# A change to a kernel

A Trainium2 kernel in raw Bass. Each change is traced through the code before it is run; then its result is given, and at the end why.

## The inputs

From the reference program:

~~~python
kernel_name = 'mk_perceiver_d2_seqx_r8_75a08e'
~~~

The reference program's inputs, by name, type and shape:

~~~text
x: float32 [8, 32, 256]
ctx_2048: float32 [8, 512, 256]
mask_BxS2_bk0: bool [8, 512]
L0_xattn_ln_w: float32 [256]
L0_xattn_ln_b: float32 [256]
L0_xattn_wq: float32 [2048, 256]
L0_xattn_wq_scale: float32 []
L0_xattn_q_in_scale: float32 [256]
L0_xattn_wqx: float32 [2048, 256]
L0_xattn_wqx_scale: float32 []
L0_xattn_qx_in_scale: float32 [256]
L0_xattn_wk: float32 [1024, 256]
L0_xattn_wk_scale: float32 []
L0_xattn_k_in_scale: float32 [256]
L0_xattn_wv: float32 [1024, 256]
L0_xattn_wv_scale: float32 []
L0_xattn_v_in_scale: float32 [256]
L0_xattn_w_kv_x: float32 [2048, 256]
L0_xattn_qln_w: float32 [128]
L0_xattn_qln_b: float32 [128]
L0_xattn_kln_w: float32 [128]
L0_xattn_kln_b: float32 [128]
L0_xattn_qxln_w: float32 [128]
L0_xattn_qxln_b: float32 [128]
L0_xattn_kxln_w: float32 [128]
L0_xattn_kxln_b: float32 [128]
L0_xattn_wproj: float32 [256, 4096]
L0_xattn_proj_w_scale: float32 []
L0_xattn_proj_in_scale: float32 []
L0_xattn_proj_smooth: float32 [4096]
L0_attn_Wxproj: float32 [129, 256]
L0_attn_Winproj: float32 [64, 256]
L0_attn_Woutproj: float32 [256, 64]
L0_attn_conv_w: float32 [256, 1, 4]
L0_attn_conv_b: float32 [256]
L0_attn_A_log: float32 [64]
L0_attn_D: float32 [256]
L0_ffn_Wr: float32 [256, 8]
L0_ffn_Wg: float32 [8, 256, 256]
L0_ffn_Wu: float32 [8, 256, 256]
L0_ffn_Wd: float32 [8, 256, 256]
L1_attn_Wq: float32 [256, 256]
L1_attn_Wk: float32 [256, 64]
L1_attn_Wv: float32 [256, 64]
L1_attn_Wo: float32 [256, 256]
L1_ffn_lut: float32 [16]
L1_ffn_gate_idx: int32 [688, 256]
L1_ffn_up_idx: int32 [688, 256]
L1_ffn_down_idx: int32 [256, 688]
~~~

## The kernel

This version passes the check below. Parts that the changes do not touch are left out, as marked.

~~~python
from contextlib import ExitStack
import concourse.bass as bass
from concourse import mybir
fp32 = mybir.dt.float32
fp32r = mybir.dt.float32r
bf16 = mybir.dt.bfloat16
u16 = mybir.dt.uint16
u8 = mybir.dt.uint8
i32 = mybir.dt.int32
ALU = mybir.AluOpType
ACT = mybir.ActivationFunctionType
AX = mybir.AxisListType.X
DS = bass.DynSlice
B, S, C, NK = 8, 32, 256, 512
T = B * S
TT, CT, KT = T // 128, C // 128, NK // 128
G, HPG, D = 8, 2, 128
NH = G * HPG
# ... lines 19 to 22 left out
SSM = 64
NE = 8
INTER, IPAD = 688, 768
IT = IPAD // 128
LUTN = 16
# ... lines 28 to 97 left out
def build(nc, io, out):
    ctx = ExitStack()
    with ctx:
# ... lines 101 to 103 left out
        def tensor(name, dtype):
            with ExitStack() as stack:
                if at[name]:
                    stack.enter_context(nc.sbuf_tensor(f"below_{name}_{dtype}", [128, at[name]], fp32))
                return stack.enter_context(nc.sbuf_tensor(f"{name}_{dtype}", [128, size[name]], dtype))
# ... lines 109 to 113 left out
        def sem(name):
            return ctx.enter_context(nc.semaphore(name))
# ... lines 116 to 128 left out
        def bank(n, *dims):
            v = PS[:, n * 512:(n + 1) * 512]
            if len(dims) == 2:
                return v[:, 0:dims[0] * dims[1]].rearrange("p (a b) -> p a b", a=dims[0])
            if len(dims) == 3:
                return v[:, 0:dims[0] * dims[1] * dims[2]].rearrange("p (a b c) -> p a b c", a=dims[0], b=dims[1])
            return v
# ... lines 136 to 149 left out
        st, mv = small(NH, 6), small(NH, 2)
        var, rs0, rs, nt = small(32), small(32), small(32), small(32)
# ... lines 152 to 169 left out
        h, hT = buf("h", TT, C), buf("hT", CT, T)
# ... lines 171 to 175 left out
        ln_var, ln_rstd, ln_done = sem("ln_var"), sem("ln_rstd"), sem("ln_done")
# ... lines 177 to 224 left out
        def stats(dve, step, n, srcs, k):
            for i, src in enumerate(srcs):
                last = nc.vector.bn_stats(st[:, i, :], src)
            step(last)
            for i in range(n):
                last = nc.vector.bn_aggr(mv[:, i, :], st[:, i, :])
            last.then_inc(ln_var, 1)
            dve.wait_ge(ln_rstd, k + 1)
        def act_rstd(act, step, n, k, src=None, scale=1.0):
# ... lines 234 to 293 left out
        def keep_clock(n, nb):
            for _ in range(n):
                nc.tensor.matmul(bank(nb), busy[:, 0:128], busy, start=True, stop=True)
        def loop_pe(pe, turn, mix_core, scores_core):
            def step(b, k, pair=None, prev=True, more=True, late_pair=None, scored=False):
                if not scored:
                    scores(b, k)
                if prev:
                    mix(b - 1, 1 - k, 0)
                maxima(b)
                if prev and more:
                    mix(b - 1, 1 - k, 1)
                    total(b - 1)
                    spread(b)
                elif prev:
                    mix(b - 1, 1 - k, 1, range(2))
                    spread(b)
                    mix(b - 1, 1 - k, 1, range(2, KT))
                    total(b - 1)
                else:
                    spread(b)
                if pair is not None:
                    values(pair, 0)
                    values(pair, 1)
                if late_pair is not None:
                    keys(b + 1, 1 - k, range(2))
                    values(late_pair, 0)
                    values(late_pair, 1)
                    keys(b + 1, 1 - k, range(2, KT))
                elif more:
                    keys(b + 1, 1 - k)
            def scores(b, k, tiles=range(KT)):
# ... lines 326 to 329 left out
                for t in tiles:
# ... lines 331 to 341 left out
                    lo = A_lo[:, b, :, :] if isinstance(b, int) else A_lo[:, DS(b, 1), :, :].rearrange(
                        "p o c m -> p (o c) m")
                    product(score_bank(b, t), k, t, A_hi, lo).then_inc(st_full, 1)
            def keys(b, k, tiles=range(KT)):
# ... lines 346 to 398 left out
            def project_core(parts):
                pe.wait_ge(ring_read["act"], reads("act", RING_AT["mix4"] + 4))
                o = bank(6, TT, C)
                for part in parts:
                    pe.wait_ge(wpc_split, part + 1)
                    pe.wait_ge(catc_ready, part + 1)
                    for i in range(4 * part, 4 * part + 4):
                        for j in range(TT):
                            cat = catc[:, i, j * 128:j * 128 + 128]
                            nc.tensor.matmul(o[:, j, :], cat, wpc_hi[:, i, :], start=i == 0 and j == 0, stop=False,
                                             skip_group_check=True)
                            last = nc.tensor.matmul(o[:, j, :], cat, wpc_lo[:, i, :], start=False, stop=i == NH - 1,
                                                    skip_group_check=True)
# ... lines 412 to 474 left out
            pe.wait_ge(sq_ready, 8 * B)
# ... lines 476 to 489 left out
        def split_A(act, b):
            if b:
                act.wait_ge(st_full, 4 * b)
            nc.scalar.activation(A_hi, A[:, b, :, :], ACT.Copy).then_inc(A_hi_ready, 1)
        def loop_act(act, self_step, read_queries, core_exponentials, smooth):
            def split_context(b, k):
                act.wait_ge(ld_ctxT[k], 8 * (b - k) + 16)
                nc.scalar.activation(ctx_hi[k], ctxT[k], ACT.Copy).then_inc(ctx_hi_ready, 1)
# ... lines 498 to 516 left out
            def step(b, k, prev=True, more=True, next_context=True):
                if b == 0:
                    squares(1, 1, 0)
                if more:
                    split_A(act, b + 1)
                if b:
                    for m in range(3):
                        leaf(act, b - 1, m)
                if prev and more:
                    inverse(b - 1)
                if next_context:
                    split_context(b + 2, k)
                if more:
                    for t in range(1 if b == 0 else 0, KT):
                        squares(b + 1, 1 - k, t)
                    key_rstd(b + 1, 1 - k)
                exponentials(b, k)
                if prev and not more:
                    inverse(b - 1)
# ... lines 536 to 568 left out
            nc.scalar.activation(nt[:, 31:32], nt[:, 0:1], ACT.Copy).then_inc(loop_over, 1)
        LUT_STEPS = 6
        def leaf(act, k, m):
            if k == 0:
                act.wait_ge(bits_ready, m + 1)
            elif k == 1:
                act.wait_ge(lut_term, m + 1)
            else:
                act.wait_ge(lut_added[m], 16 * (k - 1))
            nc.scalar.activation(lutt[:, m, :], low_bit[:, m, :], ACT.Identity, scale=lut_gap[:, k:k + 1],
                                 bias=col("lut", 2 * k)).then_inc(lut_leaf, 1)
        def term(dve, k, m):
            dve.wait_ge(lut_leaf, 3 * k + m + 1)
            nc.vector.scalar_tensor_tensor(lutt[:, m, :] if k else lutw[:, m, :], idx[:, m, :], float(2 * k),
                                           lutt[:, m, :], ALU.is_equal, ALU.mult).then_inc(lut_term, 1)
# ... lines 584 to 587 left out
        def loop_pool(pool, self_step):
            pool.wait_ge(proj_full, 6)
            for m in range(3):
                pool.dma_start(idx[:, m, :], io["idx"][:, m, :]).then_inc(ld_idx[m], 16)
# ... lines 592 to 598 left out
            nc.gpsimd.memset(nt[:, 30:31], 0.0).then_inc(loop_over, 1)
        def lo_of_A(dve, b):
            dve.wait_ge(A_hi_ready, b + 1)
            nc.vector.tensor_tensor(A_lo[:, b, :, :], A[:, b, :, :], A_hi, ALU.subtract).then_inc(A_split, 1)
        def lo_of_context(dve, b, k):
            dve.wait_ge(ctx_hi_ready, b + 1)
            nc.vector.tensor_tensor(ctx_lo[k], ctxT[k], ctx_hi[k], ALU.subtract).then_inc(ctx_split, 1)
# ... lines 606 to 612 left out
        def loop_dve(dve, self_step, quantize_core):
# ... lines 614 to 629 left out
            def split_weights():
                for i in range(4):
                    dve.wait_ge(wpx_hi_ready, i + 1)
                    nc.vector.tensor_tensor(wpx_lo[:, 4 * i:4 * i + 4, :], wpx[:, 4 * i:4 * i + 4, :],
                                            wpx_hi[:, 4 * i:4 * i + 4, :], ALU.subtract).then_inc(wpx_split, 1)
            def step(b, k, pair=None, next_context=True, late_pair=None):
                score_tiles(b, k)
                if b == 1:
                    add_core()
                    low_bits(dve, self_step, 2)
                    even_part(2)
                    lo_of_context(dve, 2, 0)
                    dve.wait_ge(bits_ready, 3)
                if b > 1:
                    lo_of_A(dve, b + 1)
                sums(b - 1, 1 - k)
                maxima(b)
                if b == 1:
                    lo_of_A(dve, 2)
                term(dve, b - 1, 0)
                shift(b, k)
                normalise(b - 1, 1 - k)
                if pair is not None:
                    read_values(pair, 0)
                    quantize_values(pair, 0)
                if next_context:
                    lo_of_context(dve, b + 2, k)
                if b == 4:
                    split_weights()
                term(dve, b - 1, 1)
                if pair is not None:
                    read_values(pair, 1)
                    quantize_values(pair, 1)
                term(dve, b - 1, 2)
                if late_pair is not None:
                    for hf in range(2):
                        read_values(late_pair, hf)
                        quantize_values(late_pair, hf)
                key_scale(b + 1, 1 - k)
            def low_of_core_weights(i):
                dve.wait_ge(wpc_hi_ready, i + 1)
                nc.vector.tensor_tensor(wpc_lo[:, 4 * i:4 * i + 4, :], wpc[:, 4 * i:4 * i + 4, :],
                                        wpc_hi[:, 4 * i:4 * i + 4, :], ALU.subtract).then_inc(wpc_split, 1)
# ... lines 673 to 712 left out
            def maxima(b):
# ... lines 714 to 716 left out
                nc.vector.tensor_tensor(mshift, mbeta, offset[:, b, :], ALU.subtract).then_inc(m_ready, 1)
# ... lines 718 to 753 left out
            nc.vector.memset(nt[:, 29:30], 0.0).then_inc(v_read, 1)
# ... lines 755 to 769 left out
            def quantize_heads(b, nb, heads):
# ... lines 771 to 780 left out
                nc.vector.tensor_tensor(catx[:, heads, b * S:(b + 1) * S], y.rearrange("p (a q) -> p a q", a=n),
                                        m.rearrange("p (a q) -> p a q", a=n), ALU.subtract).then_inc(catx_ready, 1)
# ... lines 783 to 800 left out
            nc.vector.memset(nt[:, 29:30], 0.0).then_inc(loop_over, 1)
        keysT_all, keys_all = buf("keysT", CT, B, NK), buf("keys", B, KT, C)
        o_ = [0]
        def ssm(*dims):
# ... lines 805 to 810 left out
        w_ssm, w_ssmo = buf("ssmw", CT, 4 * SSM), buf("ssmw", C, skip=4 * CT * SSM)[0:SSM, :]
        hpad, xc = buf("hpad", CT, B, S + 3), ssm(CT, T)
        diagD, diag_tap = buf("mask", CT, 128), buf("mask", 4, 128, skip=CT * 128)
        sx, sy, sz, su, sa = (ssm(T)[0:SSM, :] for _ in range(5))
        wr = buf("ssmw", CT, NE, skip=4 * CT * SSM + C)
        assert o_[0] <= 2 * 2 * CT * T, o_
        wgu = [buf(name, 2, CT * C, skip=2 * k * CT * C) for name in ("gu_a", "gu_b") for k in range(2)]
        wdn = buf("down", NE, CT * C)
        wgu_lo = [buf(name, 2, CT * C, skip=2 * k * CT * C, dtype=fp32r) for name in ("gu_a", "gu_b") for k in range(2)]
        wgu_hi = [buf("gu_hi", 2, CT * C, skip=2 * k * CT * C, dtype=fp32r) for k in range(2)]
        hT_hi, hT_lo = buf("hT_hi", CT, T, dtype=fp32r), buf("hT_lo", CT, T, dtype=fp32r)
        hT_hi_ready, hT_split, gu_hi_ready, gu_split = (sem(n) for n in (
# ... lines 823 to 832 left out
        def rot(*dims):
# ... lines 834 to 847 left out
        sgf, hm = buf("ffn", IT, T), buf("ffn", IT, T, skip=IT * T)
        ld_w = {n: sem("ld_" + n) for n in ("ssm", "keysT", "keys", "mask", "rot")}
        ld_e, ld_down = [sem(f"ld_experts{n}") for n in range(4)], sem("ld_down")
        first_ready, x_ready, turned, hT_ready, taps_ready, hpad_zero, padded, conv_full, conv_copied = (sem(n) for n in (
            "first_ready", "x_ready", "turned", "hT_ready", "taps_ready", "hpad_zero", "padded", "conv_full", "conv_copied"))
        ssm_p, conv_ready, ssm_x, soft_in, soft_out, decay, hm_ready, ssm_out_full = (sem(n) for n in (
            "ssm_p", "conv_ready", "ssm_x", "soft_in", "soft_out", "decay", "hm_ready", "ssm_out_full"))
        route_full, gap_ready, gap_tanh, gu_full, silu_ready, act_ready, down_full, moe_added = (sem(n) for n in (
            "route_full", "gap_ready", "gap_tanh", "gu_full", "silu_ready", "act_ready", "down_full", "moe_added"))
        mask_ready, sc_full, sc_shift, sc_exp, pt_full, pt_ready, read_full = (sem(n) for n in (
            "mask_ready", "sc_full", "sc_shift", "sc_exp", "pt_full", "pt_ready", "read_full"))
        qkv_full, rot_ready, v_ready, rsc_full, rsc_shift, rsc_exp, rp_ready, rmix_full, oT_ready, wo_full = (
            sem(n) for n in ("qkv_full", "rot_ready", "v_ready", "rsc_full", "rsc_shift", "rsc_exp", "rp_ready",
                             "rmix_full", "oT_ready", "wo_full"))
# ... lines 862 to 888 stand in the diff
            for j in range(TT):
                for b4 in range(4):
                    sp.dma_start(mask_raw[32 * b4:32 * b4 + 32, j, :],
                                 io["mask"][4 * j + b4:4 * j + b4 + 1, :].broadcast_to([32, NK // 4])).then_inc(ld_w["mask"], 16)
            sp.wait_ge(proj_out, 2)
            for b in range(B):
# ... lines 895 to 904 stand in the diff
            sp.dma_start(wv_r, io["wv_rot"]).then_inc(ld_w["rot"], 16)
            sp.dma_start(wo_r, io["wo_rot"]).then_inc(ld_w["rot"], 16)
            for j in range(TT):
                sp.wait_ge(x_ready, XC["ffn"] + j)
                sp.dma_start(out[:, j, :], x[:, j, :]).then_inc(stored, 16)
            sp.wait_ge(stored, 16 * TT)
        def tail_pe(pe):
            def turn_half(k, j):
                pe.wait_ge(ln_done, 2 * k + j)
                for c in range(CT):
                    last = nc.tensor.transpose(bank(TURNED[k, j], CT, 128)[:, c, :], h[:, j, c * 128:c * 128 + 128], ident)
                last.then_inc(turned, 1)
            def half(j):
                return slice(j * 128, j * 128 + 128)
# ... lines 919 to 930 left out
            pe.wait_ge(ld_w["ssm"], 48)
# ... lines 932 to 935 left out
            turn_half(1, 1)
            project_half(bank(2), 0, 0)
            pe.wait_ge(hT_ready, 1)
# ... lines 939 to 943 left out
            nc.tensor.matmul(bank(0)[0:SSM, 0:T], w_ssm[:, 0, 3 * SSM:4 * SSM], xc[:, 0, :], start=True, stop=False)
            pe.wait_ge(conv_copied, 1)
            nc.tensor.matmul(bank(0)[0:SSM, 0:T], w_ssm[:, 1, 3 * SSM:4 * SSM], xc[:, 1, :], start=False, stop=True)\
                .then_inc(ssm_x, 1)
            for c in range(CT):
# ... lines 949 to 998 stand in the diff
                k = n % 2
                pe.wait_ge(act_ready, n + 1)
                if n > 1:
                    pe.wait_ge(moe_added, n)
                o = bank(4 + k, TT, C)
                for j in halves:
                    for m in range(CT):
# ... lines 1006 to 1026 stand in the diff
                    for b in range(4 * j, 4 * j + 4):
                        q0 = 32 * (b % 4)
                        last = nc.tensor.matmul(bank(SCORED[j])[q0:q0 + 32, :], hT[:, c, b * S:b * S + S], keysT_all[:, c, b, :],
                                                start=c == 0, stop=c == CT - 1, skip_group_check=True)
                last.then_inc(sc_full, 1)
            def turn_probs(j):
                pe.wait_ge(sc_exp, j + 1)
                for t in range(KT):
                    last = nc.tensor.transpose(bank(PROBED[j], KT, 128)[:, t, :], pr[:, j, t * 128:t * 128 + 128], ident)
                last.then_inc(pt_full, 1)
            def read_mix(j):
                pe.wait_ge(pt_ready_act, j + 1)
                for t in range(KT):
                    for b in range(4 * j, 4 * j + 4):
                        q0 = 32 * (b % 4)
                        last = nc.tensor.matmul(bank(READ[j])[q0:q0 + 32, 0:C], pT[:, j, t * 128 + q0:t * 128 + q0 + 32],
                                                keys_all[:, b, t, :], start=t == 0, stop=t == KT - 1,
# ... lines 1044 to 1061 stand in the diff
                t = slice(128 * j, 128 * j + 128)
                pe.wait_ge(hT_ready, 6 + j)
                for a in range(2):
                    for c in range(CT):
                        last = nc.tensor.matmul(bank(KEYED[j], 4, 128)[:, a, :], wk_r[:, a * CT + c, :], hT[:, c, t],
                                                start=c == 0, stop=c == CT - 1)
                last.then_inc(qkv_full, 1)
                for a in range(4):
                    for c in range(CT):
                        last = nc.tensor.matmul(bank(ASKED[j], 4, 128)[:, a, :], wq_r[:, c, a * 128:(a + 1) * 128],
                                                hT[:, c, t], start=c == 0, stop=c == CT - 1)
                last.then_inc(qkv_full, 1)
                for c in range(CT):
                    last = nc.tensor.matmul(bank(VALUED[j])[:, 0:256], hT[:, c, t], wv_r[:, c, :],
# ... lines 1076 to 1108 left out
            pe.wait_ge(ld_w["rot"], 64)
# ... lines 1110 to 1131 left out
            def ffn_down(j, p):
                i0, i1 = FFN_PARTS[p]
                pe.wait_ge(ffn_ready, 2 * j + p + 1)
                for i in range(i0, i1):
                    last = nc.tensor.matmul(bank(SUMMED[j])[:, 0:C], hm[:, i, j * 128:j * 128 + 128],
                                            lutw[:, 2, i * C:(i + 1) * C], start=i == 0, stop=i == IT - 1,
                                            skip_group_check=True)
# ... lines 1139 to 1142 left out
            for m in range(2):
                pe.wait_ge(lut_added[m], 16 * (LUTN // 2 - 1))
            pe.wait_ge(hT_ready, 8)
# ... lines 1146 to 1150 left out
            pe.wait_ge(lut_added[2], 16 * (LUTN // 2 - 1))
# ... lines 1152 to 1154 left out
            pe.wait_ge(hT_ready, 9)
# ... lines 1156 to 1161 left out
        def tail_act(act, step):
            act.wait_ge(st_full, 32)
            for c in range(CT):
                nc.scalar.activation(diagD[:, c, :], ident, ACT.Copy, scale=col("ssm_d", c))
            for k in range(4):
                last = nc.scalar.activation(diag_tap[:, k, :], ident, ACT.Copy, scale=col("conv_w", 4 + k))
# ... lines 1168 to 1171 left out
            nc.scalar.activation(hpad[:, :, 0:4, 3:S + 3], bank(TURNED[1, 0], CT, 4, S), ACT.Copy).then_inc(padded, 1)
            step(nc.scalar.activation(negA[0:SSM, :], col("a_log")[0:SSM, :], ACT.Exp))
            step(nc.scalar.activation(negA[0:SSM, :], negA[0:SSM, :], ACT.Copy, scale=-1.0))
            act.wait_ge(ssm_p, 1)
            step(nc.scalar.activation(sy, bank(3)[0:SSM, 0:T], ACT.Abs))
            step(nc.scalar.activation(sy, sy, ACT.Exp, scale=-1.0))
            nc.scalar.activation(sy, sy, ACT.Ln, bias=ones[0:SSM, 0:1]).then_inc(soft_out, 1)
            act.wait_ge(conv_full, 1)
            nc.scalar.activation(xc[:, 1, :], bank(4)[:, 0:T], ACT.Identity, bias=col("conv_b", 1)).then_inc(conv_copied, 1)
            act.wait_ge(soft_in, 1)
# ... lines 1182 to 1193 stand in the diff
                act.wait_ge(hT_ready, 2 + j)
                nc.scalar.activation(hT_hi[:, :, t], hT[:, :, t], ACT.Copy).then_inc(hT_hi_ready, 1)
            def silu(n):
# ... lines 1197 to 1213 stand in the diff
                nc.scalar.activation(pr[:, j, :], pr[:, j, :], ACT.Exp, scale=-1.0, bias=amax[:, j:j + 1],
                                     accum_out=asum[:, j:j + 1]).then_inc(sc_exp, 1)
            def copy_probs(j):
                act.wait_ge(pt_full, j + 1)
                nc.scalar.activation(pT[:, j, :], bank(PROBED[j]), ACT.Copy).then_inc(pt_ready_act, 1)
            def copy_values(j):
                act.wait_ge(qkv_full, 3 * j + 3)
                nc.scalar.activation(vr[:, j, :], bank(VALUED[j])[:, 0:256], ACT.Copy).then_inc(v_ready, 1)
# ... lines 1222 to 1240 left out
            def ffn_silus(j, p):
                t = slice(128 * j, 128 * j + 128)
                i0, i1 = FFN_PARTS[p]
# ... lines 1244 to 1251 left out
        def tail_pool(pool, step):
            def deviations_of(n, halves):
                pool.wait_ge(ln_var, n + 1)
                step(nc.gpsimd.tensor_scalar(var[:, halves], mv[:, halves, 1], EPS, None, ALU.add))
                nc.gpsimd.tensor_tensor(rs[:, halves], var[:, halves], minus_half[:, halves], ALU.pow).then_inc(ln_rstd, 1)
            step(nc.gpsimd.memset(minus_half, -0.5))
# ... lines 1258 to 1264 stand in the diff
            step(nc.gpsimd.tensor_copy(mask, mask_u8))
            nc.gpsimd.tensor_scalar(negm, mask, -1.0, 1e30 * C ** 0.5, ALU.add, ALU.mult).then_inc(mask_ready, 1)
# ... lines 1267 to 1280 stand in the diff
            def first_normal(j):
                dve.wait_ge(ln_rstd, 7 + j)
                nc.vector.tensor_scalar(h[:, j, :], x[:, j, :], mv[:, j, 0:1], rs[:, j:j + 1], ALU.subtract, ALU.mult)\
                    .then_inc(ln_done, 1)
            def pad_second_half():
                dve.wait_ge(turned, 2)
                nc.vector.tensor_copy(hpad[:, :, 4:8, 3:S + 3], bank(TURNED[1, 1], CT, 4, S)).then_inc(hT_ready, 1)
            def read_turned(j):
                dve.wait_ge(turned, 3 + j)
                nc.vector.tensor_copy(hT[:, :, j * 128:j * 128 + 128], bank(TURNED[2, j], CT, 128)).then_inc(hT_ready, 1)
# ... lines 1291 to 1295 left out
            nc.vector.scalar_tensor_tensor(x[:, 1, :], bank(1)[:, 0:C], pscale, x[:, 1, :], ALU.mult, ALU.add)\
                .then_inc(x_ready, 1)
            dve.wait_ge(x_ready, XC["proj"])
# ... lines 1299 to 1305 left out
            dve.wait_ge(hT_ready, 1)
            xcv = xc[:, 0, :].rearrange("p (b s) -> p b s", b=B)
# ... lines 1308 to 1320 left out
            step(nc.vector.tensor_tensor(su, su, bank(0)[0:SSM, 0:T], ALU.mult))
            dve.wait_ge(decay, 1)
            step(nc.vector.tensor_tensor_scan(sy, sa, su, 0.0, ALU.mult, ALU.add))
            dve.wait_ge(ssm_p, 3)
# ... lines 1325 to 1342 stand in the diff
                dve.wait_ge(route_full, 1)
                iota = const("iota")[:, 0:NE].unsqueeze(1).broadcast_to([128, TT, NE])
                step(nc.vector.tensor_scalar(iota8, iota, float(NE), None, ALU.add))
                step(nc.vector.tensor_copy(logit, bank(7, TT, NE)))
            def route_best(k):
                step(nc.vector.tensor_reduce(top[:, k, :], logit, AX, ALU.max))
                step(nc.vector.tensor_tensor(eq, logit, over(top[:, k, :]), ALU.is_equal))
                step(nc.vector.scalar_tensor_tensor(cand, eq, -float(NE), iota8, ALU.mult, ALU.add))
                step(nc.vector.tensor_reduce(best[:, k, :], cand, AX, ALU.min))
                step(nc.vector.tensor_tensor(oh[k], cand, over(best[:, k, :]), ALU.is_equal))
                if k == 0:
                    step(nc.vector.scalar_tensor_tensor(logit, oh[k], -3.0e38, logit, ALU.mult, ALU.add))
                else:
                    nc.vector.tensor_tensor(gate2[:, 1, :], top[:, 1, :], top[:, 0, :], ALU.subtract).then_inc(gap_ready, 1)
            def route_weights():
# ... lines 1358 to 1361 left out
                step(nc.vector.tensor_tensor(mixt, oh[1], over(prob[:, 1, :]), ALU.mult))
                nc.vector.tensor_tensor(mixw, mixw, mixt, ALU.add).then_inc(moe_added, 1)
            def activate(n):
                k, t = n % 2, tokens(ITEMS[n][1])
# ... lines 1366 to 1372 stand in the diff
                e, halves = ITEMS[n]
                k = n % 2
                dve.wait_ge(down_full, n + 1)
                dve.wait_ge(moe_added, n + 1)
                o = bank(4 + k, TT, C)
                for j in halves:
                    last = nc.vector.scalar_tensor_tensor(x[:, j, :], o[:, j, :], mixw[:, j, e:e + 1], x[:, j, :],
# ... lines 1380 to 1390 stand in the diff
                dve.wait_ge(turned, 2 * k - 1 + j)
                nc.vector.tensor_copy(hT[:, :, 128 * j:128 * j + 128], bank(TURNED[k, j], CT, 128)).then_inc(hT_ready, 1)
# ... lines 1393 to 1430 stand in the diff
                                               ALU.min, amax[:, j:j + 1]).then_inc(sc_shift, 1)
            def read_weights(j):
                dve.wait_ge(sc_exp, j + 1)
                step(nc.vector.reciprocal(asum[:, j:j + 1], asum[:, j:j + 1]))
                step(nc.vector.tensor_tensor(asum[:, j:j + 1], asum[:, j:j + 1], attends[:, j:j + 1], ALU.mult))
            def add_read(j):
                dve.wait_ge(read_full, j + 1)
# ... lines 1438 to 1443 stand in the diff
            add_read(0)
            half_stats(4, 0)
            read_weights(1)
            half_normal(4, 0)
            read_half(4, 0)
            add_read(1)
            half_stats(4, 1)
            half_normal(4, 1)
            def rotate_keys(j):
                t = slice(128 * j, 128 * j + 128)
# ... lines 1454 to 1459 left out
            def rotate_queries(j):
                t = slice(128 * j, 128 * j + 128)
# ... lines 1462 to 1465 left out
            def rotary_shift(j):
# ... lines 1467 to 1471 left out
                nc.vector.tensor_tensor(rs_[:, m, :], rs_[:, m, :], amax[:, m].unsqueeze(2).broadcast_to([128, 16, 32]),
                                        ALU.subtract).then_inc(rsc_shift, 1)
# ... lines 1474 to 1483 left out
            def add_rotary(j):
                dve.wait_ge(wo_full, j + 1)
                nc.vector.tensor_tensor(x[:, j, :], x[:, j, :], bank(PROJECTED[j])[:, 0:C], ALU.add).then_inc(x_ready, 1)
# ... lines 1487 to 1517 left out
            for j in range(TT):
                dve.wait_ge(ffn_out, j + 1)
                nc.vector.tensor_tensor(x[:, j, :], x[:, j, :], bank(SUMMED[j])[:, 0:C], ALU.add).then_inc(x_ready, 1)
        block = ctx.enter_context(nc.Block())
        @block.sync
        def _(sp):
            sp.dma_start(x, io["x"]).then_inc(ld_x, 16)
            sp.dma_start(vec, io["vectors"]).then_inc(ld_vec, 16)
            sp.dma_start(consts, io["consts"]).then_inc(ld_const, 16)
            sp.dma_start(wkn[:, 0:1024], io["wk_nat"][:, 0:1024]).then_inc(ld_wkn, 16)
            sp.dma_start(wkn[:, 1024:2048], io["wk_nat"][:, 1024:2048]).then_inc(ld_wkn_end, 16)
            sp.dma_start(wch[0][:, :, 0:512], io["chunks"][0][:, :, 0:512]).then_inc(ld_begin, 16)
            sp.dma_start(wch[0][:, :, 512:1024], io["chunks"][0][:, :, 512:1024]).then_inc(ld_chunk[0], 16)
            sp.dma_start(wch[1], io["chunks"][1]).then_inc(ld_chunk[1], 16)
            sp.dma_start(wkT, io["wkT"]).then_inc(ld_wkT, 16)
            for n in range(2, NCH):
                sp.wait_ge(proj_full, 4 * (n - 1))
                sp.dma_start(wch[n % 2], io["chunks"][n]).then_inc(ld_chunk[n % 2], 16)
                if n == 3:
                    for b in range(2):
                        sp.dma_start(ctxT[b], io["ctxT"][b]).then_inc(ld_ctxT[b], 16)
                        sp.dma_start(keysr[b], io["ctx"][b]).then_inc(ld_ctx[b], 16)
                    sp.dma_start(wvT, io["wvT"]).then_inc(ld_wvT, 16)
            sp.wait_ge(ring_full, RING_AT["scores3"] + 1)
            sp.dma_start(wpc, io["wproj"][:, 0:NH, :]).then_inc(ld_wpc, 16)
            def load_ctxT(b, k):
                sp.wait_ge(st_full, 4 * b - 4)
                sp.dma_start(ctxT[k], io["ctxT"][DS(b, 1)].rearrange("o p c n -> (o p) c n")).then_inc(ld_ctxT[k], 16)
            def load_ctx(b, k):
                sp.wait_ge(pctx, 2 * b - 2)
                sp.dma_start(keysr[k], io["ctx"][DS(b, 1)].rearrange("o p c n -> (o p) c n")).then_inc(ld_ctx[k], 16)
            load_ctxT(2, 0)
            load_ctxT(3, 1)
            for i in range(1, 3):
# ... lines 1552 to 1555 left out
                if i == 1:
                    sp.dma_start(wpx, io["wproj"][:, NH:2 * NH, :]).then_inc(ld_wpx, 16)
# ... lines 1558 to 1561 left out
        def _(pe):
# ... lines 1563 to 1572 left out
            pe.wait_ge(ln_done, 1)
# ... lines 1574 to 1676 left out
        def _(act):
# ... lines 1678 to 1680 left out
            def read_ring(name, i, dst, **kw):
                u = RING_AT[name] + i
                act.wait_ge(ring_full, u + 1)
                nc.scalar.activation(dst, bank(4 + u % 4, *dst.shape[1:]) if len(dst.shape) > 2 else bank(4 + u % 4),
                                     ACT.Copy, **kw).then_inc(ring_read["act"], 1)
# ... lines 1686 to 1721 left out
            act.wait_ge(ln_var, 1)
            step(nc.scalar.activation(rs0[:, 0:TT], mv[:, 0:TT, 1], ACT.Ln, scale=1.0 + EPS, bias=eps_twice))
            nc.scalar.activation(rs0[:, 0:TT], rs0[:, 0:TT], ACT.Exp, scale=-0.5).then_inc(ln_rstd, 1)
            act.wait_ge(x_read, 1)
            nc.scalar.activation(lnT, bank(3, CT, T), ACT.Copy).then_inc(lnT_kept, 1)
# ... lines 1727 to 1747 left out
            nc.scalar.activation(ctx_hi[0], ctxT[0], ACT.Copy).then_inc(ctx_hi_ready, 1)
# ... lines 1749 to 1753 left out
            nc.scalar.activation(wk_hi, wkT, ACT.Copy).then_inc(wk_hi_ready, 1)
# ... lines 1755 to 1766 left out
            def smooth(n):
# ... lines 1768 to 1776 left out
                nc.scalar.activation(nt[:, 31:32], nt[:, 0:1], ACT.Copy).then_inc(ring_read["act"], 4)
# ... lines 1778 to 1788 left out
        def _(dve):
# ... lines 1790 to 1797 left out
            last.then_inc(ln_var, 1)
            dve.wait_ge(ln_var, 1)
            step(nc.vector.tensor_scalar(var[:, 0:TT], mv[:, 0:TT, 1], 1.0 + EPS, EPS * EPS, ALU.mult, ALU.add))
            dve.wait_ge(ln_rstd, 1)
# ... lines 1802 to 1805 left out
            last.then_inc(ln_done, 1)
# ... lines 1807 to 1837 left out
            def center_key_weights():
                nc.vector.tensor_tensor(key_heads, key_heads, key_means.unsqueeze(2).broadcast_to([128, CT * G, D]),
                                        ALU.subtract).then_inc(wk_centered, 1)
# ... lines 1841 to 1959 left out
def kernel(**inputs):
# ... lines 1961 to 1993 left out
    ctx = a["ctx_2048"]
# ... lines 1995 to 2028 left out
    io, sent = {}, {}
    for name, v in arrays.items():
        v = np.ascontiguousarray(v)
        sent["in_" + name] = v
        io[name] = nc.dram_tensor("in_" + name, v.shape, mybir.dt.from_np(v.dtype), kind="ExternalInput").ap()
# ... lines 2034 to 2037 left out
~~~

## The check

Each version is built for the chip and then run in the instruction-level simulator with its race detector on. The run must end, and the outputs must be finite and agree with the reference within bounds. A version can fail by a data race, a semaphore race, a deadlock, NaN or inf, wrong values, a read of memory that it has not written, or a refusal by the build. The simulator fills memory that was never written with NaN and refuses most reads of bytes that still belong to an earlier tile.

## Change 1, to the kernel above

~~~diff
--- before.py
+++ after.py
@@ -862,27 +862,28 @@
         ffn_full, ffn_silu, ffn_ready, ffn_out, stored = (sem(n) for n in (
             "ffn_full", "ffn_silu", "ffn_ready", "ffn_out", "stored"))
         oT_ready_act, pt_ready_act = sem("oT_ready_act"), sem("pt_ready_act")
-        XC = {"proj": 1, "ssm": 2, "moe": 3, "read": 5, "rot": 7, "ffn": 9}
-        ITEMS = [(e, (0, 1)) for e in range(NE - 2)] + [(e, (j,)) for j in range(TT) for e in (NE - 2, NE - 1)]
+        XC = {"proj": 1, "ssm": 2, "moe": 4, "read": 6, "rot": 8, "ffn": 10}
+        WHOLE = NE - 3
+        ITEMS = [(e, (0,)) for e in range(WHOLE, NE)] + [(e, (0, 1)) for e in range(WHOLE)] + [
+            (e, (1,)) for e in range(WHOLE, NE)]
+        FIRST = NE - WHOLE
         def tokens(halves):
             return slice(128 * halves[0], 128 * halves[-1] + 128)
-        def same_place(n):
-            return n - 2 if n < 8 else n - 4
         def gate_bank(n):
-            return {8: 6, 9: 0}.get(n, 2 * (n % 2))
-        TURNED = {(1, 0): 5, (1, 1): 6, (2, 0): 6, (2, 1): 3, (3, 0): 2, (3, 1): 3, (4, 0): 4, (4, 1): 3, (5, 0): 1, (5, 1): 1}
+            return 2 * (n % 2)
+        TURNED = {(1, 0): 5, (1, 1): 6, (2, 0): 6, (2, 1): 3, (3, 0): 6, (3, 1): 7, (4, 0): 4, (4, 1): 3, (5, 0): 1, (5, 1): 1}
         SCORED, PROBED, READ, KEYED, ASKED, VALUED = (6, 7), (0, 1), (2, 3), (6, 1), (7, 2), (0, 3)
         MIXED, PROJECTED = ((0, 1, 2, 3), (4, 5, 6, 7)), (0, 4)
         HIDDEN, SUMMED = ((2, 3, 6, 7), (0, 4, 2, 3)), (5, 6)
-        FFN_PARTS = ((0, 4), (4, 6))
+        FFN_PARTS, SSM_OUT = ((0, 4), (4, 6)), (5, 1)
         def tail_sync(sp):
             sp.wait_ge(st_full, 28)
             sp.dma_start(w_ssm, io["ssm_in"]).then_inc(ld_w["ssm"], 16)
             sp.dma_start(w_ssmo, io["ssm_out"]).then_inc(ld_w["ssm"], 16)
             sp.dma_start(wr, io["router"]).then_inc(ld_w["ssm"], 16)
             sp.wait_ge(kx_full, 64)
-            for e in range(4):
-                sp.dma_start(wgu[e], io["gate_up"][e]).then_inc(ld_e[e], 16)
+            for n in range(4):
+                sp.dma_start(wgu[n], io["gate_up"][ITEMS[n][0]]).then_inc(ld_e[n], 16)
             sp.wait_ge(st_full, 32)
             sp.dma_start(wdn, io["down"]).then_inc(ld_down, 16)
             sp.wait_ge(loop_over, 3)
@@ -895,10 +896,11 @@
                 sp.dma_start(keysT_all[:, :, b, :], io["ctxT"][b]).then_inc(ld_w["keysT"], 16)
             for b in range(4):
                 sp.dma_start(keys_all[:, b, :, :], io["ctx"][b]).then_inc(ld_w["keys"], 16)
-            for e in range(4, NE):
-                sp.wait_ge(gu_full, 2 * (e - 4) + 2)
-                sp.dma_start(wgu[e - 4], io["gate_up"][e]).then_inc(ld_e[e - 4], 16)
-                sp.dma_start(keys_all[:, e, :, :], io["ctx"][e]).then_inc(ld_w["keys"], 16)
+            for n in range(4, len(ITEMS)):
+                sp.wait_ge(gu_full, 2 * (n - 4) + 2)
+                sp.dma_start(wgu[n % 4], io["gate_up"][ITEMS[n][0]]).then_inc(ld_e[n % 4], 16)
+                if n < B:
+                    sp.dma_start(keys_all[:, n, :, :], io["ctx"][n]).then_inc(ld_w["keys"], 16)
             sp.wait_ge(x_ready, XC["moe"] + 1)
             sp.dma_start(wq_r, io["wq_rot"]).then_inc(ld_w["rot"], 16)
             sp.dma_start(wk_r.rearrange("p (a c) n -> p a c n", a=2), io["wk_rot"]).then_inc(ld_w["rot"], 16)
@@ -949,50 +951,47 @@
                 last = nc.tensor.matmul(bank(7)[0:SSM, 0:T], w_ssm[:, c, SSM:2 * SSM], hpad[:, c, :, 3:S + 3],
                                         start=c == 0, stop=c == CT - 1)
             last.then_inc(ssm_p, 1)
-            o = bank(5, TT, C)
             for j in range(TT):
                 for c in range(CT):
-                    nc.tensor.matmul(o[:, j, c * 128:c * 128 + 128], xc[:, c, j * 128:j * 128 + 128],
-                                     diagD[:, c, :], start=j == 0 and c == 0, stop=False, skip_group_check=True)
+                    nc.tensor.matmul(bank(SSM_OUT[j])[:, c * 128:c * 128 + 128], xc[:, c, j * 128:j * 128 + 128],
+                                     diagD[:, c, :], start=c == 0, stop=False, skip_group_check=True)
             pe.wait_ge(hm_ready, 1)
             for j in range(TT):
-                last = nc.tensor.matmul(o[:, j, :], sz[:, j * 128:j * 128 + 128], w_ssmo, start=False, stop=True,
-                                        skip_group_check=True)
-            last.then_inc(ssm_out_full, 1)
-            keep_clock(15, 6)
+                nc.tensor.matmul(bank(SSM_OUT[j])[:, 0:C], sz[:, j * 128:j * 128 + 128], w_ssmo, start=False, stop=True,
+                                 skip_group_check=True).then_inc(ssm_out_full, 1)
+            keep_clock(13, 6)
             turn_half(2, 0)
-            turn_half(2, 1)
             keep_clock(2, 2)
-            pe.wait_ge(hT_ready, 3)
-            o = bank(7, TT, NE)
-            for j in range(TT):
-                for c in range(CT):
-                    last = nc.tensor.matmul(o[:, j, :], hT[:, c, j * 128:j * 128 + 128], wr[:, c, :],
-                                            start=c == 0, stop=c == CT - 1)
-            last.then_inc(route_full, 1)
+            def route():
+                o = bank(7, TT, NE)
+                for j in range(TT):
+                    for c in range(CT):
+                        last = nc.tensor.matmul(o[:, j, :], hT[:, c, j * 128:j * 128 + 128], wr[:, c, :],
+                                                start=c == 0, stop=c == CT - 1)
+                last.then_inc(route_full, 1)
             def gate_up(n):
                 e, halves = ITEMS[n]
-                k, t = n % 2, tokens(halves)
+                t = tokens(halves)
                 split = len(halves) == 2
                 if split:
                     pe.wait_ge(gu_split, e + 1)
                 else:
-                    pe.wait_ge(ld_e[e % 4], 32)
+                    pe.wait_ge(ld_e[n % 4], 16 * (n // 4 + 1))
                 if n > 1:
-                    pe.wait_ge(act_ready, 7 if n == 9 else n - 1)
+                    pe.wait_ge(act_ready, n - 1)
                 for i in range(2):
                     o = bank(gate_bank(n) + i, CT, T)
                     for m in range(CT):
                         for c in range(CT):
                             w = slice(c * C + m * 128, c * C + m * 128 + 128)
                             if not split:
-                                last = nc.tensor.matmul(o[:, m, t], wgu[e % 4][:, i, w], hT[:, c, t], start=c == 0,
+                                last = nc.tensor.matmul(o[:, m, t], wgu[n % 4][:, i, w], hT[:, c, t], start=c == 0,
                                                         stop=c == CT - 1)
                                 continue
-                            nc.tensor.matmul(o[:, m, t], wgu_hi[k][:, i, w], hT_hi[:, c, t], start=c == 0, stop=False)
-                            nc.tensor.matmul(o[:, m, t], wgu_hi[k][:, i, w], hT_lo[:, c, t], start=False, stop=False)
-                            last = nc.tensor.matmul(o[:, m, t], wgu_lo[e % 4][:, i, w], hT_hi[:, c, t],
-                                                    start=False, stop=c == CT - 1)
+                            hi, lo = wgu_hi[e % 2][:, i, w], wgu_lo[n % 4][:, i, w]
+                            nc.tensor.matmul(o[:, m, t], hi, hT_hi[:, c, t], start=c == 0, stop=False)
+                            nc.tensor.matmul(o[:, m, t], hi, hT_lo[:, c, t], start=False, stop=False)
+                            last = nc.tensor.matmul(o[:, m, t], lo, hT_hi[:, c, t], start=False, stop=c == CT - 1)
                     last.then_inc(gu_full, 1)
             def down(n):
                 e, halves = ITEMS[n]
@@ -1006,21 +1005,20 @@
                         last = nc.tensor.matmul(o[:, j, :], am[k][:, m, j * 128:j * 128 + 128],
                                                 wdn[:, e, m * C:(m + 1) * C], start=m == 0, stop=m == CT - 1)
                 last.then_inc(down_full, 1)
-            pe.wait_ge(hT_split, 2)
+            pe.wait_ge(hT_ready, 2)
             gate_up(0)
+            turn_half(2, 1)
+            pe.wait_ge(hT_ready, 3)
             gate_up(1)
+            route()
             pe.wait_ge(ld_down, 16)
             down(0)
-            for n in range(2, 7):
+            gate_up(2)
+            down(1)
+            pe.wait_ge(hT_split, 2)
+            for n in range(FIRST, len(ITEMS) - 1):
                 gate_up(n)
                 down(n - 1)
-            gate_up(7)
-            gate_up(8)
-            down(6)
-            down(7)
-            gate_up(9)
-            down(8)
-            down(9)
             def read_scores(j):
                 pe.wait_ge(hT_ready, 4 + j)
                 for c in range(CT):
@@ -1044,18 +1042,18 @@
                                                 skip_group_check=True)
                 last.then_inc(read_full, 1)
             turn_half(3, 0)
-            keep_clock(2, 0)
+            gate_up(len(ITEMS) - 1)
             pe.wait_ge(ld_w["keysT"], 16 * B)
             read_scores(0)
+            down(len(ITEMS) - 2)
+            down(len(ITEMS) - 1)
+            turn_probs(0)
             turn_half(3, 1)
-            keep_clock(2, 0)
             read_scores(1)
-            turn_probs(0)
             pe.wait_ge(ld_w["keys"], 16 * B)
-            pe.wait_ge(moe_added, 11)
-            keep_clock(3, 4)
             read_mix(0)
             turn_probs(1)
+            pe.wait_ge(moe_added, len(ITEMS) + 1)
             keep_clock(3, 4)
             read_mix(1)
             def rotary_inputs(j):
@@ -1182,12 +1180,12 @@
             later = [a.rearrange("p (b s) -> p b s", b=B)[:, :, 1:S] for a in (sa, sx)]
             nc.scalar.activation(later[0], later[1], ACT.Exp, scale=negA[0:SSM, :]).then_inc(decay, 1)
             def hi_of_experts(e):
-                act.wait_ge(ld_e[e % 4], 16 * (e // 4 + 1))
+                n = e + FIRST
+                act.wait_ge(ld_e[n % 4], 16 * (n // 4 + 1))
                 if e > 1:
-                    act.wait_ge(gu_full, 2 * e - 2)
-                nc.scalar.activation(wgu_hi[e % 2], wgu[e % 4], ACT.Copy).then_inc(gu_hi_ready, 1)
+                    act.wait_ge(gu_full, 2 * n - 2)
+                nc.scalar.activation(wgu_hi[e % 2], wgu[n % 4], ACT.Copy).then_inc(gu_hi_ready, 1)
             hi_of_experts(0)
-            hi_of_experts(1)
             nc.scalar.preload_act_table(ACT.Silu)
             for j in range(TT):
                 t = slice(128 * j, 128 * j + 128)
@@ -1197,17 +1195,17 @@
                 k, t = n % 2, tokens(ITEMS[n][1])
                 act.wait_ge(gu_full, 2 * n + 1)
                 if n > 1:
-                    act.wait_ge(act_ready, same_place(n) + 1)
+                    act.wait_ge(act_ready, n - 1)
                 nc.scalar.activation(sg[k][:, :, t], bank(gate_bank(n), CT, T)[:, :, t], ACT.Silu).then_inc(silu_ready, 1)
             for n in range(len(ITEMS)):
                 silu(n)
-                if n + 2 < NE - 2:
-                    hi_of_experts(n + 2)
-                if 1 <= n <= 3:
-                    leaf(act, LUTN // 2 - 1, n - 1)
-                if n == 1:
+                if n == 0:
                     act.wait_ge(gap_ready, 1)
                     nc.scalar.activation(gate2[:, 0, :], gate2[:, 1, :], ACT.Tanh, scale=0.5).then_inc(gap_tanh, 1)
+                if 0 < n + 2 - FIRST < WHOLE:
+                    hi_of_experts(n + 2 - FIRST)
+                if FIRST <= n < FIRST + 3:
+                    leaf(act, LUTN // 2 - 1, n - FIRST)
             nc.scalar.preload_act_table_set("natural_log_exp_and_others")
             def read_exponentials(j):
                 act.wait_ge(sc_shift, j + 1)
@@ -1258,7 +1256,8 @@
             add_terms(pool, LUT_STEPS)
             for j in range(TT):
                 deviations_of(6 + j, slice(j, j + 1))
-            deviations_of(8, slice(0, TT))
+            for j in range(TT):
+                deviations_of(8 + j, slice(j, j + 1))
             pool.wait_ge(ld_w["mask"], 16 * B)
             pool.wait_ge(proj_out, 2)
             pool.wait_ge(gu_full, 7)
@@ -1267,14 +1266,8 @@
             add_terms(pool, LUT_STEPS + 1)
             for k in (3, 4, 5):
                 for j in range(TT):
-                    deviations_of(2 * k + 3 + j, slice(j, j + 1))
+                    deviations_of(2 * k + 4 + j, slice(j, j + 1))
         def tail_dve(dve, step):
-            def norm():
-                dve.wait_ge(x_ready, XC["ssm"])
-                stats(dve, step, TT, [x[:, j, :] for j in range(TT)], 8)
-                for j in range(TT):
-                    nc.vector.tensor_scalar(h[:, j, :], x[:, j, :], mv[:, j, 0:1], rs[:, j:j + 1],
-                                            ALU.subtract, ALU.mult).then_inc(ln_done, 1)
             def first_stats(j):
                 step(nc.vector.bn_stats(st[:, j, :], x[:, j, :]))
                 nc.vector.bn_aggr(mv[:, j, :], st[:, j, :]).then_inc(ln_var, 1)
@@ -1325,18 +1318,25 @@
             nc.vector.tensor_tensor(sz, sy, bank(7)[0:SSM, 0:T], ALU.mult).then_inc(hm_ready, 1)
             def lo_of_experts(e):
                 dve.wait_ge(gu_hi_ready, e + 1)
-                nc.vector.tensor_tensor(wgu_lo[e % 4], wgu[e % 4], wgu_hi[e % 2], ALU.subtract).then_inc(gu_split, 1)
+                k = (e + FIRST) % 4
+                nc.vector.tensor_tensor(wgu_lo[k], wgu[k], wgu_hi[e % 2], ALU.subtract).then_inc(gu_split, 1)
             lo_of_experts(0)
-            dve.wait_ge(ssm_out_full, 1)
-            nc.vector.tensor_tensor(x, x, bank(5, TT, C), ALU.add).then_inc(x_ready, 1)
-            norm()
-            read_turned(0)
-            read_turned(1)
             for j in range(TT):
-                t = slice(128 * j, 128 * j + 128)
-                dve.wait_ge(hT_hi_ready, 1 + j)
-                nc.vector.tensor_tensor(hT_lo[:, :, t], hT[:, :, t], hT_hi[:, :, t], ALU.subtract).then_inc(hT_split, 1)
-            lo_of_experts(1)
+                dve.wait_ge(ssm_out_full, j + 1)
+                nc.vector.tensor_tensor(x[:, j, :], x[:, j, :], bank(SSM_OUT[j])[:, 0:C], ALU.add).then_inc(x_ready, 1)
+                dve.wait_ge(x_ready, XC["ssm"] + j)
+                step(nc.vector.bn_stats(st[:, j, :], x[:, j, :]))
+                nc.vector.bn_aggr(mv[:, j, :], st[:, j, :]).then_inc(ln_var, 1)
+            for j in range(TT):
+                dve.wait_ge(ln_rstd, 9 + j)
+                nc.vector.tensor_scalar(h[:, j, :], x[:, j, :], mv[:, j, 0:1], rs[:, j:j + 1], ALU.subtract, ALU.mult)\
+                    .then_inc(ln_done, 1)
+                read_turned(j)
+            def lo_of_inputs():
+                for j in range(TT):
+                    t = slice(128 * j, 128 * j + 128)
+                    dve.wait_ge(hT_hi_ready, 1 + j)
+                    nc.vector.tensor_tensor(hT_lo[:, :, t], hT[:, :, t], hT_hi[:, :, t], ALU.subtract).then_inc(hT_split, 1)
             def over(a):
                 return a.unsqueeze(2).broadcast_to([128, TT, NE])
             def route_logits():
@@ -1366,7 +1366,7 @@
                 dve.wait_ge(silu_ready, n + 1)
                 dve.wait_ge(gu_full, 2 * n + 2)
                 if n > 1:
-                    dve.wait_ge(down_full, same_place(n) + 1)
+                    dve.wait_ge(down_full, n - 1)
                 nc.vector.scalar_tensor_tensor(am[k][:, :, t], sg[k][:, :, t], 7.0, bank(gate_bank(n) + 1, CT, T)[:, :, t],
                                                ALU.min, ALU.mult).then_inc(act_ready, 1)
             def add_expert(n):
@@ -1380,11 +1380,11 @@
                                                           ALU.mult, ALU.add)
                 last.then_inc(moe_added, 1)
             def half_stats(k, j):
-                dve.wait_ge(x_ready, 2 * k - 3 + j)
+                dve.wait_ge(x_ready, 2 * k - 2 + j)
                 step(nc.vector.bn_stats(st[:, j, :], x[:, j, :]))
                 nc.vector.bn_aggr(mv[:, j, :], st[:, j, :]).then_inc(ln_var, 1)
             def half_normal(k, j):
-                dve.wait_ge(ln_rstd, 2 * k + 4 + j)
+                dve.wait_ge(ln_rstd, 2 * k + 5 + j)
                 nc.vector.tensor_scalar(h[:, j, :], x[:, j, :], mv[:, j, 0:1], rs[:, j:j + 1], ALU.subtract, ALU.mult)\
                     .then_inc(ln_done, 1)
             def read_half(k, j):
@@ -1393,38 +1393,35 @@
             route_logits()
             route_best(0)
             activate(0)
-            lo_of_experts(2)
+            route_best(1)
             activate(1)
-            route_best(1)
-            lo_of_experts(3)
+            lo_of_inputs()
             route_weights()
             add_expert(0)
-            for n in range(2, 7):
+            activate(2)
+            lo_of_experts(1)
+            add_expert(1)
+            for n in range(FIRST, FIRST + WHOLE):
                 activate(n)
-                if n + 2 < NE - 2:
-                    lo_of_experts(n + 2)
+                if n + 2 - FIRST < WHOLE:
+                    lo_of_experts(n + 2 - FIRST)
                 add_expert(n - 1)
-                if n < 5:
-                    term(dve, LUT_STEPS + 1, n - 2)
-                if n == 4:
+                if n < FIRST + 3:
+                    term(dve, LUT_STEPS + 1, n - FIRST)
+                if n == FIRST + 3:
                     dve.wait_ge(mask_ready, 1)
                     step(nc.vector.tensor_reduce(attends, mask, AX, ALU.max))
-            activate(7)
-            activate(8)
-            add_expert(6)
-            add_expert(7)
-            dve.wait_ge(moe_added, 9)
+            n = FIRST + WHOLE
+            activate(n)
+            add_expert(n - 1)
+            dve.wait_ge(moe_added, n + 1)
             nc.vector.memset(nt[:, 29:30], 0.0).then_inc(x_ready, 1)
             half_stats(3, 0)
-            activate(9)
-            add_expert(8)
+            activate(n + 1)
             half_normal(3, 0)
-            add_expert(9)
-            dve.wait_ge(moe_added, 11)
-            nc.vector.memset(nt[:, 29:30], 0.0).then_inc(x_ready, 1)
+            add_expert(n)
             read_half(3, 0)
-            half_stats(3, 1)
-            half_normal(3, 1)
+            activate(n + 2)
             def masked_scores(j):
                 dve.wait_ge(sc_full, j + 1)
                 nc.vector.tensor_tensor_reduce(pr[:, j, :], bank(SCORED[j]), negm[:, j, :], -(C ** -0.5), 3.0e38, ALU.add,
@@ -1438,6 +1435,12 @@
                 nc.vector.scalar_tensor_tensor(x[:, j, :], bank(READ[j])[:, 0:C], asum[:, j:j + 1], x[:, j, :],
                                                ALU.mult, ALU.add).then_inc(x_ready, 1)
             masked_scores(0)
+            add_expert(n + 1)
+            add_expert(n + 2)
+            dve.wait_ge(moe_added, n + 4)
+            nc.vector.memset(nt[:, 29:30], 0.0).then_inc(x_ready, 1)
+            half_stats(3, 1)
+            half_normal(3, 1)
             read_half(3, 1)
             masked_scores(1)
             read_weights(0)
~~~

### Trace

1. The hunks, in order.
- Constants: XC shifts up by one from "moe" on. WHOLE=5 and FIRST=3. ITEMS becomes n0-2 = e5,6,7 half 0; n3-7 = e0-4 whole; n8-10 = e5,6,7 half 1. `gate_bank` becomes 2*(n%2), TURNED[3] becomes 6/7, and SSM_OUT is banks (5, 1).
- SP: expert loads go by item into slot n%4.
- PE: SSM output in two banks; `route()`, gate_up, down and the read phase are reordered.
- ACT: hi_of_experts uses slot e+3; the tanh moves to n=0, the leaves to n=3-5.
- Pool: deviations 8 and 9 per half, later ones moved by one.
- DVE: `norm` removed, halves normalised separately, MoE order changed, masked_scores(0) moved before the last adds.

2. Counters. `x_ready`: proj 1, ssm adds 2 and 3, the two memsets 4 and 5, reads 6 and 7. `half_stats` waits 2k-2+j, which is 4, 5 for k=3 and 6, 7 for k=4. `ln_var` gains one: pool waits n+1 = 9, 10 for deviations 8 and 9, then 2*3+4+0=10 gives 11. `ln_rstd` waits are 9+j and 2k+5+j = 11. `ln_done` stays 4, 5 for turn_half(2, j), as `norm` also raised it twice. All agree.

3. Does removing `norm` lose a wait? Each half has `dve.wait_ge(x_ready, XC["ssm"] + j)`, then a stepped bn_stats, bn_aggr raising `ln_var`, and a wait on `ln_rstd` 9+j before mv and rs are read. Columns are separate per j, and pool overwrites rs[:, j] only after an `ln_var` raised later than first_normal(j) on DVE. Closed.

4. SSM_OUT[1] is bank 1, a new place. Its earlier reader is `scalar_tensor_tensor(x[:, 1, :], bank(1)...)`. That raises x_ready, DVE waits XC["proj"], and the later h half 1 releases `turn_half(1, 1)`, which waits ln_done 3; PE passes it before the diagD products. Lines 939 to 943 are left out, but no printed reader of bank 1 remains. In each bank start=c==0 clears the bits; c=1 without start finds clear bits and overwrites; the sz product accumulates. The PSUM page of the Trainium skill states this rule. DVE reads bank 5 after ssm_out_full 1 while PE writes bank 1, another bank.

5. Can gate_up(0), writing banks 0 and 1, overtake DVE's read of SSM_OUT[1]? PE has `pe.wait_ge(hT_ready, 2)`, raised by read_turned(0). Both x adds come earlier on DVE, and DVE itself waited x_ready 3 after the second. Bank 0's reader (su) precedes hm_ready. Closed.

6. turn_half(2,1) writes bank 3 and gate_up(1) writes banks 2 and 3. Between them stands `pe.wait_ge(hT_ready, 3)`, raised by read_turned(1), which drains bank 3. route then reads both halves of hT into bank 7; its earlier reader (sz) came before hm_ready.

7. Slots. Item 0 reads wgu[0] after ld_e[0] 16. Item 4 (e1) loads slot 0 after gu_full 2; hi_of_experts(1) has n=4 and waits ld_e[0] 32. Item 8 (e5) loads after gu_full 10, when gate_up(4) is complete, and waits 48. Item 10 loads slot 2 after gu_full 14, completing gate_up(6). lo_of_experts(0) writes slot 3, read by item 3 as wgu_lo[3]. hi_of_experts(2) rewrites wgu_hi[0] after gu_full 8, so gate_up(3) is done, and that waited gu_split 1. SP still loads keys 4-7 for n<8, giving 128.

8. Start of the expert pipeline: is there a cycle? ACT makes hT_hi after hT_ready 3, then silu(0). silu(0) needs gu_full 1, raised before turn_half(2,1). Then ACT waits gap_ready; DVE reaches it through route_logits (PE: gate_up(1), route), activate(0) and route_best(1). Tanh follows, then silu(1), activate(1), lo_of_inputs (hT_hi already made), route_weights, add_expert(0). PE's down(0) needs act_ready 1; gate_up(2) act_ready 1; down(1) act_ready 2; gate_up(3) hT_split 2 and gu_split 1. Each has a source ahead of it.

9. Middle trip, n=5. gate_up(5) needs gu_split 3: lo_of_experts(2) is issued at DVE n=3, after hi_of_experts(2) at ACT n=3. down(4) needs moe_added 4, which is add_expert(2), issued at n=3. activate(5) needs down_full 4, which is down(3), before gate_up(5) on PE. term(7,2) needs leaf after silu(5). At n=6 mask_ready needs gu_full 7, already given. No cycle.

10. am and sg reuse: activate waits down_full n-1, silu waits act_ready n-1, gate_up waits act_ready n-1; all name item n-2, and parity buffers now alternate without exception. Uniform.

11. End. DVE: activate(8), add_expert(7) makes moe_added 9, the awaited n+1; half 0 is final. Then activate(9), half_normal(3,0), add_expert(8), read_half(3,0), activate(10), masked_scores(0), add_expert(9), add_expert(10), giving 12 = n+4. PE: gate_up(9), down(8), turn_half(3,0), gate_up(10) (act_ready 9), read_scores(0) (hT_ready 4), down(9), down(10) (moe_added 10 from add_expert(8)), turn_probs(0), turn_half(3,1). turn_probs(0) needs sc_exp 1, whose source masked_scores(0) needs only sc_full 1. Everything advances.

12. Does read_half(3,0) overwrite hT under gate_up(10)? It writes columns 0:128; items 8-10 read 128:256. Half 0's direct readers precede turn_half(3,0) on PE, and `turned` 5 orders them. read_half(3,1) waits turned 6, after gate_up(10).

13. Late banks. Bank 6: scores follow hT_ready 4, after the transpose was read. Bank 7: likewise with hT_ready 5. turn_probs(0) overwrites bank 0 of gate_up(10): sc_exp 1 follows masked_scores(0), after activate(10), which waited silu_ready 11. turn_probs(1) takes bank 1 after sc_exp 2. read_mix(0) takes bank 2, last read for item 9; PE's down(9) waited act_ready 10. keep_clock(3,4) waits moe_added 12, so add_expert(10) has left bank 4.

14. masked_scores(0) now writes pr while down(9) and down(10) may run. Where pr lies is left out, so aliasing cannot be settled; nothing printed shows an overlap. Pool's mask writes keep gu_full 7, which still follows all SSM reads.

15. Forecast: no fault found. The riskiest new access is gate_up(0) writing bank 1 behind the SSM result, closed by `pe.wait_ge(hT_ready, 2)` together with both adds preceding read_turned(0). The remaining doubt is the hidden placement of pr. The version is expected to pass.

Verdict before the run: it passes the check (chance of passing: 82 in 100).

### Result

The version passed the check.

## Why change 1 passed

A near version read memory that it had not written, or went out of bounds:

~~~text
RuntimeError: Attempt to read data for sbuf tensor gu_a_dt.float32 (id: 38) accessed memory that's potentially conflicting with
  - gu_a_dt.float32r (line 108, 
~~~

From that version to this one:

~~~diff
--- before.py
+++ after.py
@@ -1319,5 +1319,6 @@
             def lo_of_experts(e):
                 dve.wait_ge(gu_hi_ready, e + 1)
-                nc.vector.tensor_tensor(wgu_lo[e % 4], wgu[e % 4], wgu_hi[e % 2], ALU.subtract).then_inc(gu_split, 1)
+                k = (e + FIRST) % 4
+                nc.vector.tensor_tensor(wgu_lo[k], wgu[k], wgu_hi[e % 2], ALU.subtract).then_inc(gu_split, 1)
             lo_of_experts(0)
             for j in range(TT):
~~~

The easiest place to break is the slot of the in-place split. `wgu` and `wgu_lo` name the same bytes: `gu_a` holds slots 0 and 1, `gu_b` slots 2 and 3. The new ITEMS start with experts 5, 6 and 7 on half 0, so SP puts expert 5 in slot 0 and expert 0, item 3, in slot 3. The code's rule is that slot follows item, n % 4, and a whole expert e is item e + FIRST.

`k = (e + FIRST) % 4` keeps `lo_of_experts` on it: e = 0 splits slot 3, the slot that `hi_of_experts` copies and `gate_up(3)` reads as `wgu_lo[n % 4]`. Slot 0 stays plain float32 for `gate_up(0)`.

The near version kept `e % 4`. Its `lo_of_experts(0)` stands before the SSM adds, and `gate_up(0)` waits `hT_ready` 2, which follows them on DVE. So slot 0 was rewritten through the float32r name before PE read `wgu[0]` as float32. The message says this of `gu_a`: a float32 read meets bytes held by `gu_a_dt.float32r`. It names no instruction; `gate_up(0)` is the likely reader. Before the change, whole expert e was item e, so `e % 4` was the right slot.

The trace in hindsight. The forecast was right. Step 7 decided it: "lo_of_experts(0) writes slot 3, read by item 3 as wgu_lo[3]", which is exactly what the near version got wrong. Step 15 instead called bank 1 the riskiest access; that place is also closed, by `pe.wait_ge(hT_ready, 2)`. Step 14 rested on the left-out placement of `pr`, and step 4 on left-out lines about bank 1. The passing run settles both for the simulator; no chip run is shown.

To carry over. When work items are reordered so that item number and expert number part, check every slot index of a buffer that has two names: load, high part, in-place low part and matmul must all use the same number.
